# A change to a kernel

A Trainium2 kernel in raw Bass. Each change is traced through the code before it is run; then its result is given, and at the end why.

## The inputs

From the reference program:

~~~python
kernel_name = 'mk_gnn_preln_d4_gnn_r32_41b06c'
~~~

The reference program's inputs, by name, type and shape:

~~~text
x: float32 [3125, 96]
src: int32 [103125]
dst: int32 [103125]
edge_attr_64: float32 [103125, 64]
edge_weight: float32 [103125]
L1_gnn_W_e: float32 [256, 96]
L1_gnn_b_e: float32 [96]
L1_gnn_W_n: float32 [256, 96]
L1_gnn_b_n: float32 [96]
L2_gnn_W1: float32 [96, 96]
L2_gnn_b1: float32 [96]
L2_gnn_W2: float32 [96, 96]
L2_gnn_b2: float32 [96]
L2_gnn_gn1_w: float32 [96]
L2_gnn_gn1_b: float32 [96]
L2_gnn_gn1_a: float32 [96]
L2_gnn_gn2_w: float32 [96]
L2_gnn_gn2_b: float32 [96]
L2_gnn_gn2_a: float32 [96]
L3_gnn_W1: float32 [96, 96]
L3_gnn_b1: float32 [96]
L3_gnn_W2: float32 [96, 96]
L3_gnn_b2: float32 [96]
~~~

## The kernel

This version passes the check below. Parts that the changes do not touch are left out, as marked.

~~~python
# ... lines 1 to 7 stand in the diff
P = 128
N, D, E, DE = 3125, 96, 103125, 64
NT = -(-N // P)
NP = NT * P
LAST = N - (NT - 1) * P
ET = 896
EG = ET // P
WIN = 8
NW = NP // WIN
# ... lines 17 to 23 stand in the diff
ETC = TCLAMP + 16
K_STEPS, ALPHA, BETA = 10, 0.1, 0.9
THETA = BETA ** K_STEPS + ALPHA * sum(BETA ** i for i in range(K_STEPS))
LN_EPS = 1e-5
USCALE = 64.0
RING = 5
EVAC0 = 7
LOSCALE = 2048.0
class Scope:
    def __init__(self, nc, ctx, stage):
        self.nc, self.ctx, self.stage = nc, ctx, stage
    def sb(self, name, shape, dt):
        return self.ctx.enter_context(self.nc.sbuf_tensor(f"{self.stage}_{name}", shape, dt))
    def ps(self, name, shape, dt=F32):
        return self.ctx.enter_context(self.nc.psum_tensor(f"{self.stage}_{name}", shape, dt))
    def sem(self, name):
        return self.ctx.enter_context(self.nc.semaphore(f"{self.stage}_{name}"))
class Chain:
    def __init__(self, eng, sem):
        self.eng, self.sem, self.n = eng, sem, 0
    def __call__(self, ins):
# ... lines 45 to 56 stand in the diff
        rowno = m.sb("rowno", [P, P], F32)
        colno = m.sb("colno", [P, P], F32)
        ident = m.sb("ident", [P, P], F32)
        ones = m.sb("ones", [P, P], F32)
        spread = m.sb("spread", [P, 2, EG, P], F32)
        up = m.sb("up", [P, ET], F32)
        down = m.sb("down", [P, ET], F32)
        low = m.sb("low", [P, QG], F32)
        high = m.sb("high", [P, QG], F32)
        below = m.sb("below", [P, ET], F32)
        touch = m.sb("touch", [P, ET], F32)
        tileI = rowsI[:, :, :].rearrange("p c e -> p (c e)")[:, 0:ETC]
        left = spread[:, 0, :, :].rearrange("p c e -> p (c e)")[:, 0:ETC]
        r1 = m.sb("r1", [P, QG], F32)
        r2 = m.sb("r2", [P, QG], F32)
        bounds = m.sb("bounds", [P, QG, 2], F32)
        boundsI = m.sb("boundsI", [P, QG, 2], I32)
        bc = m.ps("bc", [P, 4, 512])
        s_in = [m.sem(f"edges_loaded{i}") for i in range(4)]
# ... lines 76 to 81 stand in the diff
        block = ctx.enter_context(nc.Block())
        @block.sync
        def _(sp):
            sp.dma_start(rowsI[:, :, :], dst_rows.rearrange("(c p) e -> p c e", p=P)).then_inc(s_in[0], 16)
# ... lines 86 to 94 stand in the diff
                           allow_small_or_imprecise_dtypes=True).then_inc(s_iota, 1)
            nc.gpsimd.iota(rowno[:, :], pattern=[[0, P]], base=0, channel_multiplier=1,
                           allow_small_or_imprecise_dtypes=True).then_inc(s_iota, 1)
            nc.gpsimd.iota(up[:, :], pattern=[[1, ET]], base=1, channel_multiplier=0,
                           allow_small_or_imprecise_dtypes=True).then_inc(s_iota, 1)
            nc.gpsimd.iota(down[:, :], pattern=[[-1, ET]], base=ET, channel_multiplier=0,
                           allow_small_or_imprecise_dtypes=True).then_inc(s_iota, 1)
            nc.gpsimd.iota(low[:, 0:QG - 1], pattern=[[WIN * P, QG - 1]], base=0, channel_multiplier=WIN,
                           allow_small_or_imprecise_dtypes=True).then_inc(s_iota, 1)
            nc.gpsimd.iota(high[:, 0:QG - 1], pattern=[[WIN * P, QG - 1]], base=WIN, channel_multiplier=WIN,
                           allow_small_or_imprecise_dtypes=True).then_inc(s_iota, 1)
            nc.gpsimd.iota(low[:, QG - 1:QG], pattern=[[0, 1]], base=0, channel_multiplier=P,
                           allow_small_or_imprecise_dtypes=True).then_inc(s_iota, 1)
            nc.gpsimd.iota(high[:, QG - 1:QG], pattern=[[0, 1]], base=P, channel_multiplier=P,
                           allow_small_or_imprecise_dtypes=True).then_inc(s_iota, 1)
        @block.tensor
        def _(pe):
            for b in range(2):
                pe.wait_ge(s_diag, b + 1)
                flat = spread[:, b, :, :].rearrange("p c e -> p (c e)")
                for h in range(2):
                    pe.matmul(bc[:, 2 * b + h, 0:ET // 2], ones[:, :], flat[:, h * ET // 2:(h + 1) * ET // 2],
                              start=True, stop=True).then_inc(s_bc, 1)
        @block.vector
        def _(dve):
            do = Chain(dve, s_v)
            dve.wait_ge(s_iota, 8)
            do(nc.vector.tensor_tensor(ident[:, :], rowno[:, :], colno[:, :], ALU.is_equal))
            do(nc.vector.memset(ones[:, :], 1.0))
            dve.wait_ge(s_in[0], 16)
            do(nc.vector.tensor_reduce(least[:, :], rowsI[:, :, :], AX.X, ALU.min))
            nc.vector.tensor_tensor(spread[:, 0, :, :], ident[:, :].unsqueeze(1).to_broadcast([P, EG, P]),
                                    least[:, :].unsqueeze(2).to_broadcast([P, EG, P]), ALU.mult).then_inc(s_diag, 1)
# ... lines 128 to 133 stand in the diff
                    cols = slice(h * ET // 2, (h + 1) * ET // 2)
                    do(nc.vector.tensor_scalar(below[:, cols], bc[:, h, 0:ET // 2], high[:, q:q + 1], None,
                                               ALU.is_lt))
                    do(nc.vector.scalar_tensor_tensor(touch[:, cols], bc[:, 2 + h, 0:ET // 2], low[:, q:q + 1],
                                                      below[:, cols], ALU.is_ge, ALU.mult))
                do(nc.vector.tensor_tensor(below[:, :], touch[:, :], down[:, :], ALU.mult))
                do(nc.vector.tensor_reduce(r1[:, q:q + 1], below[:, :], AX.X, ALU.max))
                do(nc.vector.tensor_tensor(touch[:, :], touch[:, :], up[:, :], ALU.mult))
                do(nc.vector.tensor_reduce(r2[:, q:q + 1], touch[:, :], AX.X, ALU.max))
# ... lines 143 to 150 stand in the diff
            do(nc.vector.tensor_scalar(tileI, srcI[:, :], 7, None, ALU.logical_shift_right))
            do(nc.vector.tensor_scalar(srcI[:, :], srcI[:, :], P - 1, None, ALU.bitwise_and))
            do(nc.vector.scalar_tensor_tensor(key[:, :], dstI[:, :], float(NT), tileI, ALU.mult, ALU.add))
            do(nc.vector.tensor_copy(smod[:, :], srcI[:, :]))
            dve.wait_ge(s_in[3], 16)
            do(nc.vector.tensor_copy(wpart[:, 0, :], weight[:, :]))
            do(nc.vector.tensor_tensor(left, weight[:, :], wpart[:, 0, :], ALU.subtract))
            do(nc.vector.tensor_copy(wpart[:, 1, :], left))
            do(nc.vector.tensor_tensor(left, left, wpart[:, 1, :], ALU.subtract))
            do(nc.vector.tensor_copy(wpart[:, 2, :], left))
def build_matrices(nc, tab_d, key, smod, wpart, CT, indeg, C_d, W_d):
    with ExitStack() as ctx:
        m = Scope(nc, ctx, "build")
        tab = m.sb("tab", [4, NW // 4, 2], I32)
        colsM = m.sb("colsM", [P, WC, CH], F16)
        colsS = m.sb("colsS", [P, P, CH], F16)
        wbase = m.sb("wbase", [P, NW], F32)
        ident = m.sb("ident16", [P, P], F16)
        rowh = m.sb("rowh", [P, P], F16)
        kw = m.sb("kw", [P, 3, CH], F16)
        M = m.sb("M", [P, 3, WC, CH], BF16)
        S = m.sb("S", [P, 3, 4, P, CH], BF16)
# ... lines 173 to 175 left out
        tp = m.ps("tp", [P, 2, 8, P], F16)
        s_const = m.sem("constants_made")
        s_tab = m.sem("table_loaded")
        s_key = m.sem("window_keys")
        s_hot = m.sem("source_onehots")
# ... lines 181 to 187 left out
        s_tp = m.sem("tile_transposed")
# ... lines 189 to 193 left out
        def _(pool):
            small = dict(allow_small_or_imprecise_dtypes=True)
            for k in range(NT):
                nc.gpsimd.iota(colsM[:, k * WIN:(k + 1) * WIN, :], pattern=[[NT, WIN], [0, CH]], base=k,
                               channel_multiplier=0, **small).then_inc(s_const, 1)
# ... lines 199 to 313 left out
def layernorm_relu(nc, do, act_do, x, out, stat, scratch, eps=LN_EPS):
# ... lines 315 to 325 left out
def propagate(nc, x_in, CT, indeg, x_out_d):
    with ExitStack() as ctx:
# ... lines 328 to 340 left out
        acc = m.ps("acc", [P, RING, 512])
# ... lines 342 to 349 left out
        s_acc = m.sem("products_done")
# ... lines 351 to 411 left out
        def _(act):
# ... lines 413 to 417 left out
            def step(nxt, n):
                for k in range(NT + 1):
                    if k < NT:
                        act.wait_ge(s_acc, n + k + 1)
                        nc.scalar.activation(lo[:, k % RING, :], acc[:, k % RING, D:2 * D], ACT.Copy,
                                             scale=1.0 / LOSCALE).then_inc(s_lo, 1)
                        if nxt is not None:
                            act.wait_ge(s_new, n + k + 1)
                            nc.scalar.activation(U[:, nxt, k, 0, :], v[:, k % RING, :], ACT.Copy).then_inc(s_hi, 1)
                    if k >= 1 and nxt is not None:
                        act.wait_ge(s_d, n + k)
                        nc.scalar.activation(U[:, nxt, k - 1, 1, :], d[:, (k - 1) % RING, :], ACT.Copy,
                                             scale=LOSCALE).then_inc(s_u, 1)
# ... lines 431 to 436 left out
        def _(pe):
            pe.sem_inc(s_lo, RING)
            pe.sem_inc(s_s, RING)
            pe.wait_ge(s_one, 1)
            for k in range(NT):
                for t in range(NT):
                    mm = pe.matmul(deg[:, k:k + 1], CT[:, t, k * P:(k + 1) * P], one[:, :],
                                   start=(t == 0), stop=(t == NT - 1))
            mm.then_inc(s_deg, 1)
            def step(cur, n):
                for k in range(NT):
                    pe.wait_ge(s_lo, n + k + 1)
                    pe.wait_ge(s_s, n + k + 1)
                    for t in range(NT):
                        if k == 0:
                            pe.wait_ge(s_u, n + t + 1)
                        mm = pe.matmul(acc[:, k % RING, 0:2 * D], CT[:, t, k * P:(k + 1) * P],
                                       U[:, cur, t, :, :].rearrange("p a f -> p (a f)"),
                                       start=(t == 0), stop=(t == NT - 1))
                    mm.then_inc(s_acc, 1)
            with pe.Fori(0, K_STEPS - 2, 2) as i:
                for b in range(2):
# ... lines 459 to 471 stand in the diff
        Pn = m.sb("Pn", [P, NT, D2], F32)
        Qf = m.sb("Qf", [P, NT, D2], F32)
        tp = m.ps("tp", [P, 2, 512])
        prod = m.ps("prod", [P, 2, 512])
        s_x = m.sem("x_loaded")
        s_w = m.sem("weights_loaded")
        s_c = m.sem("iotas_made")
# ... lines 479 to 483 left out
        s_tp = m.sem("h_turned")
        s_hT = m.sem("turned_h_out")
# ... lines 486 to 491 left out
        def _(sp):
            sp.dma_start(x[:, :, :], x_in.rearrange("(k p) f -> p k f", p=P)).then_inc(s_x, 16)
            for i, (w, b) in enumerate(((We, be), (Wn, bn))):
                sp.dma_start(W[:, 0, i * D:(i + 1) * D], w[0:D, :]).then_inc(s_w, 16)
                sp.dma_start(W[:, 1, i * D:(i + 1) * D], w[D:2 * D, :]).then_inc(s_w, 16)
                sp.dma_start(bias[:, i * D:(i + 1) * D],
                             b.rearrange("(o f) -> o f", o=1).to_broadcast([P, D])).then_inc(s_w, 16)
            sp.wait_ge(s_P, NT)
            sp.dma_start(P_d.rearrange("(k p) f -> p k f", p=P), Pn[:, :, :]).then_inc(s_st, 16)
            sp.wait_ge(s_st, 16)
        @block.gpsimd
        def _(pool):
            nc.gpsimd.iota(colno[:, :], pattern=[[1, P]], base=0, channel_multiplier=0,
                           allow_small_or_imprecise_dtypes=True).then_inc(s_c, 1)
            nc.gpsimd.iota(rowno[:, :], pattern=[[0, P]], base=0, channel_multiplier=1,
                           allow_small_or_imprecise_dtypes=True).then_inc(s_c, 1)
        @block.vector
        def _(dve):
            do = Chain(dve, s_v)
            def root():
                dve.sem_inc(s_var, 1)
                dve.wait_ge(s_root, 1)
            dve.wait_ge(s_c, 2)
            nc.vector.tensor_tensor(ident[:, :], rowno[:, :], colno[:, :], ALU.is_equal).then_inc(s_id, 1)
            dve.wait_ge(s_x, 16)
            layernorm_relu(nc, do, root, x[:, :, :], h[:, :, :], stat, Qf[:, :, 0:D])
            dve.sem_inc(s_h, 1)
            do(nc.vector.tensor_tensor(x[:, :, :], x[:, :, :], h[:, :, :], ALU.add))
            dve.wait_ge(s_w, 96)
            for k in range(NT):
                dve.wait_ge(s_P, k + 1)
                nc.vector.tensor_tensor(Qf[:, k, :], prod[:, k % 2, D2:2 * D2], bias[:, :], ALU.add).then_inc(s_Q, 1)
# ... lines 524 to 530 left out
        def _(act):
            act.wait_ge(s_var, 1)
            nc.scalar.sqrt(stat[:, 2, :], stat[:, 1, :]).then_inc(s_root, 1)
            for k in range(NT):
                act.wait_ge(s_tp, k + 1)
                nc.scalar.activation(hT[:, k % 2, :], tp[0:D, k % 2, 0:P], ACT.Copy).then_inc(s_hT, 1)
                act.wait_ge(s_pr, k + 1)
                nc.scalar.activation(Pn[:, k, :], prod[:, k % 2, 0:D2], ACT.Copy).then_inc(s_P, 1)
        @block.tensor
        def _(pe):
# ... lines 541 to 543 left out
            for k in range(NT + 1):
                if k < NT:
                    if k >= 2:
                        pe.wait_ge(s_hT, k - 1)
                    pe.transpose(tp[0:D, k % 2, 0:P], h[:, k, :], ident[:, :]).then_inc(s_tp, 1)
                if k >= 1:
                    pe.wait_ge(s_hT, k)
                    if k >= 3:
# ... lines 552 to 601 stand in the diff
        s_abs = m.sem("magnitudes_made")
        s_e = m.sem("exponentials_made")
        s_l = m.sem("logarithms_made")
# ... lines 605 to 619 stand in the diff
            sp.dma_start(tab[:, :, :], tab_d[(QG - 1) * P:(QG - 1) * P + NT, :].rearrange("(o q) b -> o q b", o=1)).then_inc(s_tab, 16)
            sp.dma_start(dstI[:, :], dst_cols).then_inc(s_dst, 16)
            sp.dma_start(ew[:, :], w_cols).then_inc(s_ew, 16)
# ... lines 623 to 740 stand in the diff
            do(nc.vector.reciprocal(cnt, cnt))
            do(nc.vector.tensor_tensor(agg[:, :, 0:D], agg[:, :, 0:D], cnt.unsqueeze(2).to_broadcast([P, NT, D]), ALU.mult))
            nc.vector.tensor_tensor(x[:, :, :], x[:, :, :], agg[:, :, 0:D], ALU.add).then_inc(s_fin, 1)
# ... lines 744 to 856 stand in the diff
        C = m.sb("C", [P, NT, NT, P], F16)
        x = m.sb("x", [P, NT, D], F32)
        h = m.sb("h", [P, NT, D], F32)
        cv = m.sb("cv", [P, NT, D], F32)
        U = m.sb("U", [P, NT, 3, D], BF16)
        ident = m.sb("ident", [P, P], F32)
# ... lines 863 to 872 left out
        tp = m.ps("tp", [P, 2, 512])
        acc = m.ps("acc", [P, 4, 512])
# ... lines 875 to 878 left out
        s_c = m.sem("iotas_made")
# ... lines 880 to 885 left out
        s_tp = m.sem("h_turned")
        s_hT = m.sem("turned_h_out")
# ... lines 888 to 892 left out
        s_acc = m.sem("aggregates_done")
# ... lines 894 to 904 left out
        def _(sp):
            sp.dma_start(x[:, :, :], x_in.rearrange("(k p) f -> p k f", p=P)).then_inc(s_x, 16)
# ... lines 907 to 1030 left out
    holder, last, uses, loads = [None] * slots, [None] * slots, [], []
# ... lines 1032 to 1038 left out
        last[s] = u
        uses.append((j, s, not hit))
    return uses, loads
def weighted_gcn(nc, x_in, W_d, wdeg, layers, out):
    RW = 12
    orders = (list(range(NT)), list(range(NT))[::-1])
    uses, loads = stream_plan(orders, RW)
    with ExitStack() as ctx:
# ... lines 1047 to 1050 left out
        V = m.sb("V", [P, NT, D], F32)
        ident = m.sb("ident", [P, P], F32)
        colno = m.sb("colno", [P, P], F32)
        W = m.sb("W", [D, 2, D], F32)
        bias = m.sb("bias", [P, 2, D], F32)
# ... lines 1056 to 1060 left out
        tp = m.ps("tp", [P, 2, 512])
        acc = m.ps("acc", [P, 4, 512])
# ... lines 1063 to 1065 left out
        s_c = m.sem("iotas_made")
# ... lines 1067 to 1070 left out
        s_tp = m.sem("h_turned")
        s_hT = m.sem("turned_h_out")
        s_pr = m.sem("hV_done")
        s_V = m.sem("scaled_made")
        s_acc = m.sem("aggregates_done")
        s_o = m.sem("conv_tiles_made")
        s_exp = m.sem("exponentials_wanted")
        s_e = m.sem("exponentials_made")
# ... lines 1079 to 1102 left out
        def _(dve):
# ... lines 1104 to 1140 left out
            dve.sem_inc(s_exp, 1)
            do(nc.vector.tensor_tensor(x[:, :, :], x[:, :, :], h[:, :, :], ALU.add))
            dve.wait_ge(s_e, 1)
            do(nc.vector.tensor_reduce(tot, V[:, :, :], AX.X, ALU.add))
            dve.sem_inc(s_exp, 1)
            dve.wait_ge(s_e, 2)
            nc.vector.tensor_tensor(x[:, :, :], x[:, :, :], stat[:, 2, :].unsqueeze(2).to_broadcast([P, NT, D]),
                                    ALU.subtract).then_inc(s_fin, 1)
        @block.scalar
        def _(act):
# ... lines 1151 to 1154 left out
            for i in range(NL):
                for k in range(NT):
                    act.wait_ge(s_tp, i * NT + k + 1)
                    nc.scalar.activation(hT[:, k % 2, :], tp[0:D, k % 2, 0:P], ACT.Copy).then_inc(s_hT, 1)
            act.wait_ge(s_exp, 1)
            nc.scalar.activation(V[:, :, :], h[:, :, :], ACT.Exp).then_inc(s_e, 1)
            act.wait_ge(s_exp, 2)
            nc.scalar.activation(stat[:, 2, :], stat[:, 1, :], ACT.Ln).then_inc(s_e, 1)
        @block.tensor
        def _(pe):
            pe.wait_ge(s_par, 16 * 2 * NL)
            seen = {}
            for i in range(NL):
                base = i * NT
                pe.wait_ge(s_h, i + 1)
                for k in range(NT):
                    if k >= 2:
                        pe.wait_ge(s_V, base + k - 1)
                    pe.transpose(tp[0:D, k % 2, 0:P], h[:, k, :], ident[:, :]).then_inc(s_tp, 1)
                    pe.wait_ge(s_hT, base + k + 1)
                    pe.matmul(tp[:, k % 2, P:P + D], hT[:, k % 2, :], W[:, i, :], start=True, stop=True).then_inc(s_pr, 1)
                for n in range(NT):
# ... lines 1177 to 1182 left out
                    for k in range(NT):
                        if n == 0:
                            pe.wait_ge(s_V, base + k + 1)
                        mm = pe.matmul(acc[:, n % 4, 0:D], ring[:, s, k, :], V[:, k, :],
                                       start=(k == 0), stop=(k == NT - 1))
                    mm.then_inc(s_acc, 1)
def gnn(nc, x, src_cols, dst_cols, dst_rows, attr, w_cols, We, be, Wn, bn, W1, b1, W2, b2,
        g1w, g1b, g1a, g2w, g2b, g2a, V1, c1, V2, c2, out):
# ... lines 1191 to 1196 stand in the diff
        o = Scope(nc, outer, "all6")
        indeg = o.sb("indeg", [P, NT * 5], F32)
        CT = o.sb("CT", [P, NT, NP], F16)
        with ExitStack() as ctx:
            m = Scope(nc, ctx, "all7")
# ... lines 1202 to 1214 stand in the diff
           L2_gnn_W1, L2_gnn_b1, L2_gnn_W2, L2_gnn_b2, L2_gnn_gn1_w, L2_gnn_gn1_b, L2_gnn_gn1_a,
           L2_gnn_gn2_w, L2_gnn_gn2_b, L2_gnn_gn2_a, L3_gnn_W1, L3_gnn_b1, L3_gnn_W2, L3_gnn_b2):
    import numpy as np
# ... lines 1218 to 1224 left out
    def columns(a):
        return np.ascontiguousarray(a.reshape(ET, P)[:ETC].T)
    dst_p = padded(dst, ET * P, NO_NODE)
    arrays = {
        "x": padded(x, NP),
# ... lines 1230 to 1249 left out
~~~

## The check

Each version is built for the chip and then run in the instruction-level simulator with its race detector on. The run must end, and the outputs must be finite and agree with the reference within bounds. A version can fail by a data race, a semaphore race, a deadlock, NaN or inf, wrong values, a read of memory that it has not written, or a refusal by the build. The simulator fills memory that was never written with NaN and refuses most reads of bytes that still belong to an earlier tile.

## Change 1, to the kernel above

~~~diff
--- before.py
+++ after.py
@@ -1,7 +1,8 @@
 from contextlib import ExitStack
 import concourse.bass as bass
 from concourse import mybir
-F32, F16, BF16, I32 = mybir.dt.float32, mybir.dt.float16, mybir.dt.bfloat16, mybir.dt.int32
+F32, F16, BF16 = mybir.dt.float32, mybir.dt.float16, mybir.dt.bfloat16
+I32, I16 = mybir.dt.int32, mybir.dt.int16
 ALU = mybir.AluOpType
 ACT = mybir.ActivationFunctionType
 AX = mybir.AxisListType
@@ -17,7 +18,7 @@
 WPT = P // WIN
 WC = WIN * NT
 CH = 4
-ECH = 6
+SE = 6
 NO_NODE = 4000
 QG = 5
 TCLAMP = -(-E // P)
@@ -45,12 +46,13 @@
         self.n += 1
         ins.then_inc(self.sem, 1)
         self.eng.wait_ge(self.sem, self.n)
-def edge_ranges(nc, src_cols, dst_cols, dst_rows, w_cols, tab_d, key, smod, wpart):
+def edge_ranges(nc, src_cols, dst_cols, dst_rows, w_cols, tab_d, row_d, key, smod, wpart):
     with ExitStack() as ctx:
         m = Scope(nc, ctx, "ranges")
         srcI = m.sb("srcI", [P, ETC], I32)
         dstI = m.sb("dstI", [P, ETC], I32)
         rowsI = m.sb("rowsI", [P, EG, P], I32)
+        rows16 = m.sb("rows16", [P, EG, P], I16)
         weight = m.sb("weight", [P, ETC], F32)
         least = m.sb("least", [P, EG], F32)
         most = m.sb("most", [P, EG], F32)
@@ -76,6 +78,7 @@
         s_iota = m.sem("iotas_made")
         s_diag = m.sem("diagonals_made")
         s_bc = m.sem("bounds_broadcast")
+        s_r16 = m.sem("small_targets_made")
         s_bounds = m.sem("bounds_made")
         s_tab = m.sem("bounds_stored")
         s_v = m.sem("ranges_dve_chain")
@@ -86,9 +89,11 @@
             sp.dma_start(srcI[:, :], src_cols).then_inc(s_in[1], 16)
             sp.dma_start(dstI[:, :], dst_cols).then_inc(s_in[2], 16)
             sp.dma_start(weight[:, :], w_cols).then_inc(s_in[3], 16)
+            sp.wait_ge(s_r16, 1)
+            sp.dma_start(row_d.rearrange("o (c p e) -> p (o c) e", p=P, e=P), rows16[:, :, :]).then_inc(s_tab, 16)
             sp.wait_ge(s_bounds, 1)
             sp.dma_start(tab_d.rearrange("(q p) b -> p q b", p=P), boundsI[:, :, :]).then_inc(s_tab, 16)
-            sp.wait_ge(s_tab, 16)
+            sp.wait_ge(s_tab, 32)
         @block.gpsimd
         def _(pool):
             nc.gpsimd.iota(colno[:, :], pattern=[[1, P]], base=0, channel_multiplier=0,
@@ -128,6 +133,8 @@
             do(nc.vector.tensor_reduce(most[:, :], rowsI[:, :, :], AX.X, ALU.max))
             nc.vector.tensor_tensor(spread[:, 1, :, :], ident[:, :].unsqueeze(1).to_broadcast([P, EG, P]),
                                     most[:, :].unsqueeze(2).to_broadcast([P, EG, P]), ALU.mult).then_inc(s_diag, 1)
+            do(nc.vector.tensor_copy(rows16[:, :, :], rowsI[:, :, :]))
+            dve.sem_inc(s_r16, 1)
             dve.wait_ge(s_bc, 4)
             for q in range(QG):
                 for h in range(2):
@@ -143,8 +150,6 @@
             do(nc.vector.tensor_scalar(bounds[:, :, 0], r1[:, :], -1.0, float(ET), ALU.mult, ALU.add))
             do(nc.vector.tensor_scalar(bounds[:, :, 0], bounds[:, :, 0], float(TCLAMP), None, ALU.min))
             do(nc.vector.scalar_tensor_tensor(bounds[:, :, 1], bounds[:, :, 0], 1.0, r2[:, :], ALU.add, ALU.max))
-            do(nc.vector.scalar_tensor_tensor(bounds[:, QG - 1:QG, 1], bounds[:, QG - 1:QG, 0], float(ECH + 1),
-                                              r2[:, QG - 1:QG], ALU.add, ALU.max))
             nc.vector.tensor_copy(boundsI[:, :, :], bounds[:, :, :]).then_inc(s_bounds, 1)
             dve.wait_ge(s_in[1], 16)
             dve.wait_ge(s_in[2], 16)
@@ -459,13 +464,15 @@
                     step(b, i * NT + b * NT)
             step(0, (K_STEPS - 2) * NT)
             step(1, (K_STEPS - 1) * NT)
-def node_terms(nc, x_in, We, be, Wn, bn, P_d, x, Q3, ident, colno):
+def node_terms(nc, x_in, We, be, Wn, bn, P_d, x, Q3):
     D2 = 2 * D
     with ExitStack() as ctx:
         m = Scope(nc, ctx, "terms1")
         h = m.sb("h", [P, NT, D], F32)
         stat = m.sb("stat", [P, 3, NT], F32)
         rowno = m.sb("rowno", [P, P], F32)
+        colno = m.sb("colno", [P, P], F32)
+        ident = m.sb("ident", [P, P], F32)
         W = m.sb("W", [D, 2, D2], F32)
         bias = m.sb("bias", [P, D2], F32)
         hT = m.sb("hT", [D, 2, P], F32)
@@ -552,50 +559,45 @@
                         pe.wait_ge(s_Q, k - 2)
                     pe.matmul(prod[:, (k - 1) % 2, 0:2 * D2], hT[:, (k - 1) % 2, :],
                               W[:, :, :].rearrange("p s f -> p (s f)"), start=True, stop=True).then_inc(s_pr, 1)
-def gated_edges(nc, x_in, src_cols, dst_cols, w_cols, attr, We, be, Wn, bn, tab_d, P_d, x_out_d, wdeg):
+def gated_edges(nc, x_in, src_cols, dst_cols, w_cols, attr, We, be, Wn, bn, tab_d, row_d, P_d, x_out_d, wdeg):
     D2 = 2 * D
     with ExitStack() as ctx:
         m = Scope(nc, ctx, "layer1")
         x = m.sb("x", [P, NT, D], F32)
         Q3 = m.sb("Q3", [P, NT, 3, D2], BF16)
-        ident = m.sb("ident", [P, P], F32)
-        colno = m.sb("colno", [P, P], F32)
+        node_terms(nc, x_in, We, be, Wn, bn, P_d, x, Q3)
         agg = m.sb("agg", [P, NT, D + 2], F32)
-        node_terms(nc, x_in, We, be, Wn, bn, P_d, x, Q3, ident, colno)
-        srcs = m.sb("srcs", [P, 3, 2], I32)
         dstF = m.sb("dstF", [P, ETC], F32)
         dstI = m.sb("dstI", [P, ETC], I32)
         ew = m.sb("ew", [P, ETC], F32)
         tab = m.sb("tab", [1, NT, 2], I32)
-        jbase = m.sb("jbase", [P, NT], F32)
+        nodes = m.sb("nodes", [P, NP], F32)
+        nodeno = m.sb("nodeno", [P, NT], F32)
         Wa = m.sb("Wa", [DE, D2], F32)
-        zero = m.sb("zero", [P, P], BF16)
-        rel = m.sb("rel", [P, ECH], F32)
         count = m.sb("count", [P, NT], F32)
-        at = m.sb("at", [DE, 3, 2 * P], F32)
-        R = m.sb("R", [P, 3, 2, D2], F32)
-        hot = m.sb("hot", [P, 3, 2, P], F32)
-        hotT = m.sb("hotT", [P, 3, 2, P], BF16)
-        z = m.sb("z", [P, 3, 2, D2], F32)
-        y = m.sb("y", [P, 3, 2, D2], F32)
-        G = m.sb("G", [P, 3, 2, D + 2], F32)
-        zp = m.ps("zp", [P, 3, 512])
-        tp = m.ps("tp", [P, 512])
-        acc = m.ps("acc", [P, 512])
+        srcs = m.sb("srcs", [P, 2, SE], I32)
+        at = m.sb("at", [DE, 2, SE * P], F32)
+        rows = m.sb("rows", [P, 2, SE * P], I16)
+        R = m.sb("R", [P, 2, SE, D2], F32)
+        hot = m.sb("hot", [P, 2, SE, P], F32)
+        hotT = m.sb("hotT", [P, 2, SE, P], BF16)
+        z = m.sb("z", [P, 2, SE, D2], F32)
+        y = m.sb("y", [P, 2, SE, D2], F32)
+        G = m.sb("G", [P, 2, SE, D + 2], F32)
+        zp = [m.ps(f"zp{h}", [P, SE // 2, 512]) for h in range(2)]
+        acc = [m.ps(f"acc{h}", [P, 512]) for h in range(2)]
         s_c = m.sem("constants_made")
         s_tab = m.sem("ranges_loaded")
         s_dst = m.sem("targets_loaded")
         s_w = m.sem("weights_loaded")
         s_ew = m.sem("edge_weights_loaded")
-        s_at = [m.sem(f"attributes_loaded{k}") for k in range(3)]
-        s_ix = [m.sem(f"sources_loaded{k}") for k in range(3)]
-        s_R = [m.sem(f"source_terms_gathered{k}") for k in range(3)]
-        s_gs = m.sem("gathers_begun")
-        s_begun = m.sem("loads_begun")
-        s_rel = m.sem("relative_targets_made")
+        s_at = [m.sem(f"attributes_loaded{h}") for h in range(2)]
+        s_rows = [m.sem(f"target_rows_loaded{h}") for h in range(2)]
+        s_ix = [m.sem(f"sources_loaded{h}") for h in range(2)]
+        s_R = [m.sem(f"source_terms_gathered{h}") for h in range(2)]
+        s_taken = m.sem("waits_taken")
         s_hot = m.sem("onehots_made")
-        s_tp = m.sem("onehots_turned")
-        s_hT = m.sem("turned_onehots_out")
+        s_hT = m.sem("turned_onehots_made")
         s_att = m.sem("attribute_products_done")
         s_z = m.sem("z_summed")
         s_add = m.sem("z_out")
@@ -605,15 +607,15 @@
         s_ms = m.sem("gate_log_and_message_made")
         s_g = m.sem("gates_made")
         s_G = m.sem("gated_messages_made")
-        s_seg = m.sem("pair_aggregated")
-        s_agg = m.sem("node_tile_out")
+        s_seg = m.sem("step_aggregated")
+        s_acc = m.sem("sums_accumulated")
         s_v = m.sem("dve_chain")
         s_st = m.sem("x_stored")
         s_fin = m.sem("x_updated")
         block = ctx.enter_context(nc.Block())
         def ranges(eng, j):
             t0 = eng.value_load(tab[0:1, bass.ds(j, 1), 0:1], min_val=0, max_val=TCLAMP)
-            end = eng.value_load(tab[0:1, bass.ds(j, 1), 1:2], min_val=ECH + 1, max_val=TCLAMP + ECH + 1)
+            end = eng.value_load(tab[0:1, bass.ds(j, 1), 1:2], min_val=1, max_val=TCLAMP + 1)
             return t0, end
         @block.sync
         def _(sp):
@@ -623,118 +625,130 @@
             sp.dma_start(Wa[:, 0:D], We[2 * D:, :]).then_inc(s_w, 16)
             sp.dma_start(Wa[:, D:], Wn[2 * D:, :]).then_inc(s_w, 16)
             sp.wait_ge(s_tab, 16)
-            n = sp.alloc_register("sp_pairs")
+            n = sp.alloc_register("sp_steps")
             sp.reg_mov(n, 0)
-            def chunk(t):
-                c = sp.snap(n)
-                for k in range(3):
-                    sp.wait_ge(s_add, c + k + 1)
-                    sp.sem_inc(s_begun, 1)
-                    sp.dma_start(srcs[:, k, :], src_cols[:, bass.ds(t + 2 * k, 2)]).then_inc(s_ix[k], 16)
-                    sp.wait_ge(s_att, c + k + 1)
-                    sp.dma_start(at[:, k, :], attr[:, bass.ds(t * P + 2 * k * P, 2 * P)]).then_inc(s_at[k], 16)
-                sp.reg_add(n, n, 3)
             with sp.Fori(0, NT) as j:
                 t0, end = ranges(sp, j)
-                with sp.Fori(t0, end, ECH) as t:
-                    chunk(t)
+                with sp.Fori(t0, end, 2 * SE) as t:
+                    p = sp.snap(n)
+                    for h in range(2):
+                        first = t + h * SE
+                        sp.wait_ge(s_hT, p + h + 1)
+                        sp.sem_inc(s_taken, 1)
+                        sp.dma_start(rows[:, h, :], row_d[:, bass.ds(first * P, SE * P)].to_broadcast([P, SE * P])).then_inc(s_rows[h], 16)
+                        sp.wait_ge(s_att, p + h + 1)
+                        sp.sem_inc(s_taken, 1)
+                        sp.dma_start(at[:, h, :], attr[:, bass.ds(first * P, SE * P)]).then_inc(s_at[h], 16)
+                        sp.wait_ge(s_add, p + h + 1)
+                        sp.sem_inc(s_taken, 1)
+                        sp.dma_start(srcs[:, h, :], src_cols[:, bass.ds(first, SE)]).then_inc(s_ix[h], 16)
+                    sp.reg_add(n, n, 2)
             sp.wait_ge(s_fin, 1)
             sp.dma_start(x_out_d.rearrange("(k p) f -> p k f", p=P), x[:, :, :]).then_inc(s_st, 16)
             sp.wait_ge(s_st, 16)
         @block.gpsimd
         def _(pool):
-            nc.gpsimd.iota(jbase[:, :], pattern=[[P, NT]], base=0, channel_multiplier=0,
+            nc.gpsimd.iota(nodes[:, :], pattern=[[1, NP]], base=0, channel_multiplier=0,
                            allow_small_or_imprecise_dtypes=True).then_inc(s_c, 1)
-            nc.gpsimd.memset(zero[:, :], 0.0).then_inc(s_c, 1)
-            nc.gpsimd.memset(G[:, :, :, D + 1:D + 2], 1.0).then_inc(s_c, 1)
+            nc.gpsimd.iota(nodeno[:, :], pattern=[[P, NT]], base=0, channel_multiplier=1,
+                           allow_small_or_imprecise_dtypes=True).then_inc(s_c, 1)
             pool.wait_ge(s_tab, 16)
-            n = pool.alloc_register("pool_chunks")
-            pool.reg_mov(n, 0)
+            loads = pool.alloc_register("pool_loads")
+            pool.reg_mov(loads, 0)
             with pool.Fori(0, NT) as j:
                 t0, end = ranges(pool, j)
-                with pool.Fori(t0, end, ECH):
-                    pool.reg_add(n, n, 16)
-                    c = pool.snap(n)
-                    for k in range(3):
-                        pool.wait_ge(s_ix[k], c)
-                        pool.sem_inc(s_gs, 1)
-                        for u in range(2):
+                with pool.Fori(t0, end, 2 * SE):
+                    pool.reg_add(loads, loads, 16)
+                    loaded = pool.snap(loads)
+                    for h in range(2):
+                        pool.wait_ge(s_ix[h], loaded)
+                        pool.sem_inc(s_taken, 1)
+                        for u in range(SE):
                             nc.gpsimd.indirect_dma_start(
-                                R[:, k, u, :], None, P_d,
-                                bass.IndirectOffsetOnAxis(ap=srcs[:, k, u:u + 1], axis=0)).then_inc(s_R[k], 16)
+                                R[:, h, u, :], None, P_d,
+                                bass.IndirectOffsetOnAxis(ap=srcs[:, h, u:u + 1], axis=0)).then_inc(s_R[h], 16)
         @block.vector
         def _(dve):
             do = Chain(dve, s_v)
-            dve.wait_ge(s_c, 3)
+            nc.vector.memset(agg[:, :, :], 0.0).then_inc(s_c, 1)
+            nc.vector.memset(z[:, 1, :, :], 0.0).then_inc(s_c, 1)
+            nc.vector.memset(y[:, 1, :, :], 0.0).then_inc(s_c, 1)
+            nc.vector.memset(hot[:, :, :, :], 0.0).then_inc(s_c, 1)
+            nc.vector.memset(G[:, :, :, :], 0.0).then_inc(s_c, 1)
+            dve.wait_ge(s_c, 7)
+            nc.vector.memset(G[:, :, :, D + 1:D + 2], 1.0).then_inc(s_c, 1)
             dve.wait_ge(s_dst, 16)
             do(nc.vector.tensor_copy(dstF[:, :], dstI[:, :]))
+            dve.wait_ge(s_c, 8)
             dve.wait_ge(s_ew, 16)
             dve.wait_ge(s_tab, 16)
-            n = dve.alloc_register("dve_pairs")
+            n = dve.alloc_register("dve_steps")
             dve.reg_mov(n, 0)
+            loads = dve.alloc_register("dve_loads")
+            dve.reg_mov(loads, 0)
             gathered = dve.alloc_register("dve_gathered")
             dve.reg_mov(gathered, 0)
-            def relative(t, j, c):
-                dve.wait_ge(s_hot, c + 1)
-                nc.vector.tensor_scalar(rel[:, :], dstF[:, bass.ds(t, ECH)], jbase[:, bass.ds(j, 1)], None,
-                                        ALU.subtract).then_inc(s_rel, 3)
-                dve.wait_ge(s_rel, c + 3)
-            def onehots(k, t, p):
-                dve.wait_ge(s_seg, p + 1)
-                nc.vector.tensor_copy(G[:, k, :, D:D + 1], ew[:, bass.ds(t + 2 * k, 2)].unsqueeze(2))
-                nc.vector.tensor_tensor(hot[:, k, :, :], colno[:, :].unsqueeze(1).to_broadcast([P, 2, P]),
-                                        rel[:, 2 * k:2 * k + 2].unsqueeze(2).to_broadcast([P, 2, P]),
+            last = dve.alloc_register("dve_last_node_tile")
+            dve.reg_mov(last, 0)
+            def turned(h, j, loaded):
+                dve.wait_ge(s_rows[h], loaded)
+                nc.vector.tensor_scalar(hotT[:, h, :, :].rearrange("p u e -> p (u e)"), rows[:, h, :],
+                                        nodeno[:, bass.ds(j, 1)], None, ALU.is_equal).then_inc(s_hT, 1)
+            def onehots(h, t, j):
+                nc.vector.tensor_copy(G[:, h, :, D:D + 1], ew[:, bass.ds(t + h * SE, SE)].unsqueeze(2))
+                nc.vector.tensor_tensor(hot[:, h, :, :],
+                                        nodes[:, bass.ds(j * P, P)].unsqueeze(1).to_broadcast([P, SE, P]),
+                                        dstF[:, bass.ds(t + h * SE, SE)].unsqueeze(2).to_broadcast([P, SE, P]),
                                         ALU.is_equal).then_inc(s_hot, 1)
-            def add(k, p, c):
+            def add(h, p, arrived):
                 dve.wait_ge(s_z, p + 1)
-                dve.wait_ge(s_R[k], c)
-                nc.vector.tensor_tensor(z[:, k, :, :], zp[:, k, 0:2 * D2].rearrange("p (u f) -> p u f", u=2),
-                                        R[:, k, :, :], ALU.add).then_inc(s_add, 1)
-            def logs(k, p):
-                dve.wait_ge(s_l, p + 1)
-                nc.vector.scalar_tensor_tensor(z[:, k, :, 0:D], z[:, k, :, 0:D], 0.0, y[:, k, :, 0:D],
-                                               ALU.min, ALU.subtract)
-                nc.vector.scalar_tensor_tensor(z[:, k, :, D:], z[:, k, :, D:], 0.0, y[:, k, :, D:],
-                                               ALU.max, ALU.add).then_inc(s_ms, 1)
-            def gated(k, p):
-                dve.wait_ge(s_g, p + 1)
-                nc.vector.tensor_tensor(G[:, k, :, 0:D], y[:, k, :, 0:D], z[:, k, :, D:],
+                dve.wait_ge(s_R[h], arrived)
+                dve.wait_ge(s_G, p + 1)
+                nc.vector.tensor_tensor(z[:, h, :, :].rearrange("p (b u) f -> p b (u f)", b=SE // 2),
+                                        zp[h][:, :, 0:2 * D2],
+                                        R[:, h, :, :].rearrange("p (b u) f -> p b (u f)", b=SE // 2),
+                                        ALU.add).then_inc(s_add, 1)
+            def logs(h, p):
+                dve.wait_ge(s_l, p + 2)
+                nc.vector.scalar_tensor_tensor(z[:, h, :, D:], z[:, h, :, D:], 0.0, y[:, h, :, D:],
+                                               ALU.max, ALU.add)
+                nc.vector.scalar_tensor_tensor(z[:, h, :, 0:D], z[:, h, :, 0:D], 0.0, y[:, h, :, 0:D],
+                                               ALU.min, ALU.subtract).then_inc(s_ms, 1)
+            def gated(h, p):
+                dve.wait_ge(s_g, p + 2)
+                nc.vector.tensor_tensor(G[:, h, :, 0:D], y[:, h, :, 0:D], z[:, h, :, D:],
                                         ALU.mult).then_inc(s_G, 1)
+            def accumulate(h, p, j):
+                dve.wait_ge(s_seg, p + 3)
+                into = agg[:, bass.ds(j, 1), :]
+                nc.vector.tensor_tensor(into, into, acc[h][:, 0:D + 2].unsqueeze(1), ALU.add).then_inc(s_acc, 1)
             with dve.Fori(0, NT) as j:
                 t0, end = ranges(dve, j)
-                a = dve.snap(n)
-                dve.reg_add(gathered, gathered, 32)
-                now = dve.snap(gathered)
-                relative(t0, j, a)
-                for k in range(3):
-                    onehots(k, t0, a + k)
-                    if k >= 1:
-                        add(k - 1, a + (k - 1), now)
-                    if k >= 2:
-                        logs(k - 2, a + (k - 2))
-                        gated(k - 2, a + (k - 2))
-                with dve.Fori(t0 + ECH, end, ECH) as t:
-                    c = dve.snap(n) + 3
-                    before = dve.snap(gathered)
-                    dve.reg_add(gathered, gathered, 32)
-                    now = dve.snap(gathered)
-                    relative(t, j, c)
-                    for k in range(3):
-                        onehots(k, t, c + k)
-                        add((k + 2) % 3, c + (k - 1), before if k == 0 else now)
-                        logs((k + 1) % 3, c + (k - 2))
-                        gated((k + 1) % 3, c + (k - 2))
-                    dve.reg_add(n, n, 3)
-                b = dve.snap(n) + 3
-                add(2, b - 1, dve.snap(gathered))
-                logs(1, b - 2)
-                gated(1, b - 2)
-                logs(2, b - 1)
-                gated(2, b - 1)
-                dve.wait_ge(s_seg, b + 3)
-                nc.vector.tensor_copy(agg[:, bass.ds(j, 1), :], acc[:, 0:D + 2].unsqueeze(1)).then_inc(s_agg, 1)
-                dve.reg_add(n, n, 3)
-            dve.wait_ge(s_agg, NT + 1)
+                with dve.Fori(t0, end, 2 * SE) as t:
+                    p = dve.snap(n)
+                    before = nc.s_assert_within(dve.snap(last), 0, NT - 1,
+                                                skip_runtime_bounds_check_because="zero or a past j of the loop")
+                    dve.reg_add(loads, loads, 16)
+                    loaded = dve.snap(loads)
+                    dve.reg_add(gathered, gathered, 16 * SE)
+                    arrived = dve.snap(gathered)
+                    for h in range(2):
+                        turned(h, j, loaded)
+                    for h in range(2):
+                        add(h, p + h, arrived)
+                        logs(1 - h, p + (h - 1))
+                        accumulate(h, p + (h - 2), before)
+                        onehots(h, t, j)
+                        gated(1 - h, p + (h - 1))
+                    dve.reg_mov(last, j)
+                    dve.reg_add(n, n, 2)
+            end = dve.snap(n)
+            logs(1, end - 1)
+            accumulate(0, end - 2, NT - 1)
+            gated(1, end - 1)
+            dve.wait_ge(s_acc, end + 3)
+            accumulate(1, end - 1, NT - 1)
+            dve.wait_ge(s_acc, end + 4)
             cnt = count[:, :]
             do(nc.vector.tensor_copy(wdeg[:, :], agg[:, :, D]))
             do(nc.vector.tensor_scalar(cnt, agg[:, :, D + 1], 1.0, None, ALU.max))
@@ -744,113 +758,81 @@
         @block.scalar
         def _(act):
             act.preload_act_table_set("natural_log_exp_and_others")
+            act.sem_inc(s_l, 1)
+            act.wait_ge(s_c, 8)
             act.wait_ge(s_tab, 16)
-            n = act.alloc_register("act_pairs")
+            n = act.alloc_register("act_steps")
             act.reg_mov(n, 0)
-            def turned(k, p):
-                act.wait_ge(s_tp, p + 1)
-                nc.scalar.activation(hotT[:, k, :, :], tp[:, 0:2 * P].rearrange("p (u e) -> p u e", u=2),
-                                     ACT.Copy).then_inc(s_hT, 1)
-            def magnitude(k, p):
-                act.wait_ge(s_add, p + 1 + 3)
-                nc.scalar.activation(y[:, k, :, :], z[:, k, :, :], ACT.Abs).then_inc(s_abs, 1)
-            def gates(k, p):
-                act.wait_ge(s_ms, p + 1)
-                nc.scalar.activation(y[:, k, :, 0:D], z[:, k, :, 0:D], ACT.Exp).then_inc(s_g, 1)
-            def softplus(k, p):
+            def gates(h, p):
+                act.wait_ge(s_ms, p + 2)
+                nc.scalar.activation(y[:, h, :, 0:D], z[:, h, :, 0:D], ACT.Exp).then_inc(s_g, 1)
+            def magnitude(h, p):
+                act.wait_ge(s_add, p + 3)
+                nc.scalar.activation(y[:, h, :, :], z[:, h, :, :], ACT.Abs).then_inc(s_abs, 1)
+            def softplus(h, p):
                 act.wait_ge(s_abs, p + 1)
-                nc.scalar.activation(y[:, k, :, :], y[:, k, :, :], ACT.Exp, scale=-1.0).then_inc(s_e, 1)
+                nc.scalar.activation(y[:, h, :, :], y[:, h, :, :], ACT.Exp, scale=-1.0).then_inc(s_e, 1)
                 act.wait_ge(s_e, p + 1)
-                nc.scalar.activation(y[:, k, :, :], y[:, k, :, :], ACT.Ln, bias=1.0).then_inc(s_l, 1)
+                nc.scalar.activation(y[:, h, :, :], y[:, h, :, :], ACT.Ln, bias=1.0).then_inc(s_l, 1)
             with act.Fori(0, NT) as j:
                 t0, end = ranges(act, j)
-                a = act.snap(n)
-                for k in range(3):
-                    turned(k, a + k)
-                    if k >= 1:
-                        magnitude(k - 1, a + (k - 1))
-                    if k >= 2:
-                        gates(k - 2, a + (k - 2))
-                    if k >= 1:
-                        softplus(k - 1, a + (k - 1))
-                with act.Fori(t0 + ECH, end, ECH):
-                    c = act.snap(n) + 3
-                    for k in range(3):
-                        turned(k, c + k)
-                        magnitude((k + 2) % 3, c + (k - 1))
-                        gates((k + 1) % 3, c + (k - 2))
-                        softplus((k + 2) % 3, c + (k - 1))
-                    act.reg_add(n, n, 3)
-                b = act.snap(n) + 3
-                magnitude(2, b - 1)
-                gates(1, b - 2)
-                softplus(2, b - 1)
-                gates(2, b - 1)
-                act.reg_add(n, n, 3)
+                with act.Fori(t0, end, 2 * SE):
+                    p = act.snap(n)
+                    for h in range(2):
+                        magnitude(h, p + h)
+                        gates(1 - h, p + (h - 1))
+                        softplus(h, p + h)
+                    act.reg_add(n, n, 2)
+            gates(1, act.snap(n) - 1)
         @block.tensor
         def _(pe):
-            pe.sem_inc(s_add, 3)
-            pe.sem_inc(s_att, 3)
-            pe.sem_inc(s_seg, 3)
-            pe.sem_inc(s_hT, 1)
-            pe.sem_inc(s_hot, 1)
-            pe.sem_inc(s_agg, 1)
-            pe.wait_ge(s_c, 3)
+            pe.sem_inc(s_add, 2)
+            pe.sem_inc(s_att, 2)
+            pe.sem_inc(s_hT, 2)
+            pe.sem_inc(s_acc, 2)
+            pe.sem_inc(s_hot, 2)
+            pe.sem_inc(s_G, 1)
+            pe.wait_ge(s_c, 8)
             pe.wait_ge(s_w, 32)
             pe.wait_ge(s_tab, 16)
-            n = pe.alloc_register("pe_pairs")
+            n = pe.alloc_register("pe_steps")
             pe.reg_mov(n, 0)
             loads = pe.alloc_register("pe_loads")
             pe.reg_mov(loads, 0)
-            def sums(k, p, c, j):
-                pe.wait_ge(s_hot, p + 2)
-                pe.wait_ge(s_hT, p + 1)
-                for u in range(2):
-                    mm = pe.transpose(tp[:, u * P:(u + 1) * P], hot[:, k, u, :], ident[:, :])
-                mm.then_inc(s_tp, 1)
+            def sums(h, p, loaded, j):
                 pe.wait_ge(s_add, p + 1)
-                pe.wait_ge(s_at[k], c)
-                for u in range(2):
-                    mm = pe.matmul(zp[:, k, u * D2:(u + 1) * D2], at[:, k, u * P:(u + 1) * P], Wa[:, :],
-                                   start=(u == 0), stop=False, skip_group_check=True)
+                pe.wait_ge(s_at[h], loaded)
+                for u in range(SE):
+                    mm = pe.matmul(zp[h][:, u // 2, u % 2 * D2:(u % 2 + 1) * D2], at[:, h, u * P:(u + 1) * P],
+                                   Wa[:, :], start=(u % 2 == 0), stop=False, skip_group_check=True)
                 mm.then_inc(s_att, 1)
-                pe.wait_ge(s_hT, p + 2)
-                for u in range(2):
+                pe.wait_ge(s_hT, p + 3)
+                for u in range(SE):
                     for part in range(3):
-                        mm = pe.matmul(zp[:, k, u * D2:(u + 1) * D2], hotT[:, k, u, :],
+                        mm = pe.matmul(zp[h][:, u // 2, u % 2 * D2:(u % 2 + 1) * D2], hotT[:, h, u, :],
                                        Q3[:, bass.ds(j, 1), part, :].rearrange("p o f -> p (o f)"),
                                        start=False, stop=(part == 2), skip_group_check=True)
                 mm.then_inc(s_z, 1)
-            def aggregate(k, p):
-                pe.wait_ge(s_G, p + 1)
-                for u in range(2):
-                    mm = pe.matmul(acc[:, 0:D + 2], hot[:, k, u, :], G[:, k, u, :],
-                                   start=False, stop=(u == 1), skip_group_check=True)
+            def aggregate(h, p):
+                pe.wait_ge(s_hot, p + 3)
+                pe.wait_ge(s_acc, p + 3)
+                pe.wait_ge(s_G, p + 3)
+                for u in range(SE):
+                    mm = pe.matmul(acc[h][:, 0:D + 2], hot[:, h, u, :], G[:, h, u, :],
+                                   start=(u == 0), stop=(u == SE - 1))
                 mm.then_inc(s_seg, 1)
             with pe.Fori(0, NT) as j:
                 t0, end = ranges(pe, j)
-                pe.wait_ge(s_agg, j + 1)
-                pe.matmul(acc[:, 0:D + 2], zero[:, :], zero[:, 0:D + 2], start=True, stop=False,
-                          skip_group_check=True)
-                a = pe.snap(n)
-                pe.reg_add(loads, loads, 16)
-                l0 = pe.snap(loads)
-                for k in range(3):
-                    sums(k, a + k, l0, j)
-                    if k >= 2:
-                        aggregate(k - 2, a + (k - 2))
-                with pe.Fori(t0 + ECH, end, ECH):
-                    c = pe.snap(n) + 3
+                with pe.Fori(t0, end, 2 * SE):
+                    p = pe.snap(n)
                     pe.reg_add(loads, loads, 16)
-                    lc = pe.snap(loads)
-                    for k in range(3):
-                        sums(k, c + k, lc, j)
-                        aggregate((k + 1) % 3, c + (k - 2))
-                    pe.reg_add(n, n, 3)
-                b = pe.snap(n) + 3
-                aggregate(1, b - 2)
-                aggregate(2, b - 1)
-                pe.reg_add(n, n, 3)
+                    loaded = pe.snap(loads)
+                    for h in range(2):
+                        sums(h, p + h, loaded, j)
+                        aggregate(h, p + (h - 2))
+                    pe.reg_add(n, n, 2)
+            for h in range(2):
+                aggregate(h, pe.snap(n) + (h - 2))
 def residual_gcn(nc, x_in, C_d, layers, x_out_d):
     with ExitStack() as ctx:
         m = Scope(nc, ctx, "layer2")
@@ -1191,6 +1173,7 @@
     tab_d = nc.dram_tensor("range_table", [QG * P, 2], I32, kind="Internal").ap()
     C_d = nc.dram_tensor("C_blocks", [NT, P, NP], F16, kind="Internal").ap()
     W_d = nc.dram_tensor("W_blocks", [NT, P, NP], F32, kind="Internal").ap()
+    row_d = nc.dram_tensor("target_rows", [1, ET * P], I16, kind="Internal").ap()
     P_d = nc.dram_tensor("source_terms", [NP, 2 * D], F32, kind="Internal").ap()
     x1_d, x2_d, x3_d = (nc.dram_tensor(f"x_after_{i}", [NP, D], F32, kind="Internal").ap() for i in range(3))
     with ExitStack() as outer:
@@ -1202,13 +1185,13 @@
             key = m.sb("key", [P, ETC], F32)
             smod = m.sb("smod", [P, ETC], F16)
             wpart = m.sb("wpart", [P, 3, ETC], BF16)
-            edge_ranges(nc, src_cols, dst_cols, dst_rows, w_cols, tab_d, key, smod, wpart)
+            edge_ranges(nc, src_cols, dst_cols, dst_rows, w_cols, tab_d, row_d, key, smod, wpart)
             build_matrices(nc, tab_d, key, smod, wpart, CT, indeg, C_d, W_d)
         propagate(nc, x, CT, indeg, x1_d)
     with ExitStack() as outer:
         o = Scope(nc, outer, "all8")
         wdeg = o.sb("wdeg", [P, NT], F32)
-        gated_edges(nc, x1_d, src_cols, dst_cols, w_cols, attr, We, be, Wn, bn, tab_d, P_d, x2_d, wdeg)
+        gated_edges(nc, x1_d, src_cols, dst_cols, w_cols, attr, We, be, Wn, bn, tab_d, row_d, P_d, x2_d, wdeg)
         residual_gcn(nc, x2_d, C_d, ((W1, b1, g1w, g1b, g1a), (W2, b2, g2w, g2b, g2a)), x3_d)
         weighted_gcn(nc, x3_d, W_d, wdeg, ((V1, c1), (V2, c2)), out)
 def kernel(x, src, dst, edge_attr_64, edge_weight, L1_gnn_W_e, L1_gnn_b_e, L1_gnn_W_n, L1_gnn_b_n,
~~~

### Trace

1. Hunks in order.
 - Constants: `I16` is added and `ECH` becomes `SE = 6`.
 - `edge_ranges`: `rows16` [P,7,128] I16, semaphore `s_r16`, a store to `row_d`, `s_tab` waited to 32, and the override of the last bounds column removed.
 - `node_terms`: `colno` and `ident` become local.
 - `gated_edges`: two slots of six tiles, `zp` 2×3 banks, `acc` 2×1 bank, `agg` accumulated on DVE, `hotT` made by comparison, new semaphores `s_rows`, `s_taken`, `s_acc`.
 - SP, Pool, DVE, ACT and PE loops are rewritten with step 12.
 - `gnn`: new DRAM tensor `row_d` [1, ET*P].

2. Space in `edge_ranges`, bytes per partition. Outer: CT 160000, indeg 500, key 3288, smod 1644, wpart 4932, together 170364. Inner: srcI, dstI, weight 9864; rowsI 3584; least and most 56; four [P,P] F32 2048; spread 7168; up, down, below, touch 14336; low, high, r1, r2 80; bounds pair 80; together 37216. With `rows16` 1792 the sum is 209372. The Trainium skill (SBUF page) gives 224 KiB less 16 KiB, 212992. About 3.6 KB remains, more than padding of small tensors can use.

3. Space in `gated_edges`: x 9600, Q3 28800, agg 9800, dstF/dstI/ew 9864, nodes 12800, tab, nodeno, Wa and count about 1170, srcs 48, at 6144, rows 3072, R 9216, hot 6144, hotT 3072, z and y 18432, G 4704. That is near 123 KB. PSUM is 3+3+1+1 = 8 banks, exactly full; `node_terms` has left its scope by then.

4. Who writes `row_d`? `do(tensor_copy(rows16, rowsI))` waits for completion, then `sem_inc(s_r16, 1)`, then SP stores. The flat index is (c*128+p)*128+e, and `dst_rows` row c*128+p is the same edge tile. Values reach 4000, which fits I16. Merging `(o c)` has o of size 1. Both stores add 16 to `s_tab`, and the only wait is the total, 32. `tileI` overwrites `rowsI` later, behind the chained copy.

5. Table bounds. The end is max(t0+1, r2), with t0 ≤ 806 and end ≤ 807. Padding tiles have least 4000, not below 3200, so r2 ≤ 806. With t ≤ 806 the second half starts at 812 and ends at 818 ≤ ETC = 822; `row_d` reaches 104704 ≤ 114688. Surplus tiles compare full node numbers, so their one-hots are zero and nothing counts twice.

6. `s_c`: Pool gives 2, five DVE memsets give 7, DVE waits 7, then the ones column makes 8. ACT and PE wait 8. Only DVE can give the eighth, so 7 is unambiguous.

7. First trip, p=0. Initial values: s_add 2, s_att 2, s_hT 2, s_acc 2, s_hot 2, s_G 1, s_l 1. SP loads rows[0] (s_hT≥1), at[0], srcs[0], then slot 1. Can DVE raise a seeded semaphore before PE seeds it? `turned` needs rows, loaded after s_hT was seeded. All the other DVE increments of seeded semaphores follow `add`, which needs s_z from PE. The question closes.

8. Still p=0. PE sums(0,0) gives s_z 1. aggregate(0,-2) needs s_hot≥1, s_acc≥1, s_G≥1 and multiplies the zeroed hot[0] by the finite G[0]; s_seg is 1. DVE add(0,0), then logs(1,-1) on zeroed z[1] and y[1] with s_l≥1, then accumulate(0,-2) on s_seg≥1 adds zero to agg[0]. onehots(0) follows. gated(1,-1) needs s_g≥1: ACT magnitude(0,0) on s_add≥3, then gates(1,-1) on s_ms≥1, gives exp(0)=1. G[1] becomes 1·0, s_G 2. PE aggregate(1,-1) needs s_G≥2. Unwritten z[0], y[0] and hotT are not read before being written.

9. Half h=1: add(1,1) on s_z≥2 and s_G≥2; logs(0,0) on s_l≥2 from softplus(0,0); accumulate(1,-1) on s_seg≥2; onehots(1); gated(0,0) on s_g≥2. ACT reaches gates(0,0) after magnitude(1,1), which only needs add(1,1). No cycle appears.

10. Middle trip, slot reuse. rows[h]: SP waits s_hT≥p+h+1, so turned(p+h-2) is complete. at: s_att likewise. srcs and R: s_add≥p+h+1, and that add had waited for `s_R`. hotT[h]: the previous add waited for s_z. zp[h]: PE waits s_add≥p+1, which is add(p-2). hot[h] and G's edge-weight column: onehots follows accumulate, which waited s_seg. z[h] and y[h]: add waits s_G≥p+1, the completion of gated(p-2), and ACT's magnitude follows s_add. Each DMA semaphore is drained before its slot is loaded again; six gathers count 96 per trip.

11. Is the read-modify-write of `agg` ordered between accumulate(0,p-2) and accumulate(1,p-1)? The s_acc wait of aggregate(1,p-1) is ≥p+2 and reaches accumulate(p-3) only. But it also waits s_G≥p+2, raised by gated(1,p-1), issued on DVE after accumulate(0,p-2). The Trainium skill (PSUM page) calls VectorE's queue strict FIFO. That instruction's completion comes after the accumulate's, and the next accumulate waits for the resulting s_seg. The following pair has gated(0,p) in the same role.

12. `before`: both accumulates of a trip belong to the preceding trip, whose j is in `last`. At p=0 it is 0 with zero data. Every j has at least one trip, so NT-1 is right at the end.

13. Last trip, end=n. logs(1,end-1) on s_l≥end+1; PE aggregate(0,end-2) needs s_hot, s_acc and s_G ≥end+1, all reached. gated(1,end-1) needs s_g≥end+1, from ACT's trailing gates. s_acc reaches end+3, then end+4, as waited.

14. PSUM. In each zp bank `start=(u % 2 == 0)` clears the bits, the odd tile's 192 columns then overwrite, and the Q3 products add. As the Trainium skill's PSUM page puts it, a start clears the bank's bits but not its data, so this is sound. DVE reads zp[h] after s_z while PE works in other banks; acc[0] and acc[1] are separate. `add` has one PSUM input; [P,3,384] matches z and R regrouped.

15. Operands. `turned` compares I16 rows with an F32 pointer scalar and writes BF16 0/1 in SBUF. nodeno is p+128j, so hotT is [node, edge] as the matmul needs. The row broadcast is a source with partition step 0, which may repeat. `s_taken` is never waited. Wait expressions such as p-2+3 are positive when complete; an intermediate below zero at p=0 is a builder matter that the code does not settle.

16. Weighing: counts, slots, banks and ranges all close. The riskiest new access is the repeated update of `agg`, closed by `pe.wait_ge(s_G, p + 3)` in `aggregate`. Remaining doubt lies in the builder's treatment of register expressions and the tight `edge_ranges` space. The forecast is a pass.

Verdict before the run: it passes the check (chance of passing: 82 in 100).

### Result

The version passed the check.

## Why change 1 passed

A near version failed with a data race:

~~~text
RaceCondition: Single-core race (core 0)
READ(layer1_z) without proper synchronization with prior op WRITE(layer1_z) which is DVE instruction #3265, but this READ is only synchronized with DVE instructions through #3264.
Prior Instruction I-6911 : DVE TensorScalarPtr out=[dt.float32@layer1_z_set+1248:[[2304, 128], [192, 6], [1, 96]]] in=[dt.float32@layer1_z_set+1248:[[2304, 128], [192, 6], [1, 96]], 0, dt.float32@layer1_y_set+1248:[[2304, 128], [192, 6], [1, 96]]] op0=AluOpType.max reverse0=False op1=AluOpType.add reverse1=False apply_transpose=False is_tensor_scalar_addr=False is_scalar_tensor_tensor=True is_tensor_tensor_scan=False negate_second_output=False 
[cut]
~~~

From that version to this one (the hunks that bear on the fault; 11 others are left out):

~~~diff
--- before.py
+++ after.py
@@ -712,8 +711,8 @@
             def logs(h, p):
                 dve.wait_ge(s_l, p + 2)
+                nc.vector.scalar_tensor_tensor(z[:, h, :, D:], z[:, h, :, D:], 0.0, y[:, h, :, D:],
+                                               ALU.max, ALU.add)
                 nc.vector.scalar_tensor_tensor(z[:, h, :, 0:D], z[:, h, :, 0:D], 0.0, y[:, h, :, 0:D],
                                                ALU.min, ALU.subtract).then_inc(s_ms, 1)
-                nc.vector.scalar_tensor_tensor(z[:, h, :, D:], z[:, h, :, D:], 0.0, y[:, h, :, D:],
-                                               ALU.max, ALU.add)
             def gated(h, p):
                 dve.wait_ge(s_g, p + 2)
~~~

The most delicate place is `logs`. It issues two DVE writes into `z`, and only one of them raises `s_ms`.

`gated` later reads `z[:, h, :, D:]` behind `s_g`. ACT raises `s_g` in `gates` after waiting for `s_ms`. Now the `ALU.max` write of `D:` comes first and the `ALU.min` write carries `.then_inc(s_ms, 1)`. Its completion covers the earlier write too, since the PSUM page of the Trainium skill calls VectorE's queue strict FIFO.

In the near version the `ALU.min` write came first with the increment, and the `ALU.max` write followed with none. The message names DVE #3265, an add/max write at offset 1248 = 1152 + 96. That is slot 1, columns `D:`, so it is the `ALU.max` of `logs(1, ...)`. The read is synchronized only through #3264, likely the `ALU.min`. The reader is not named; it is likely `gated(1, ...)`, whose `s_g` wait reaches the increment on `ALU.min` and no further.

The rule, for two VectorE instructions as in the message: a read needs a wait or an explicit drain that covers the writing instruction, and queue order alone does not count. The new `dve.wait_ge(s_G, p + 1)` in `add` and the three waits in `aggregate` guard other accesses. Their separate effect was not run.

On a chip. No chip run of this version is shown, and a pass in the simulator leaves that open.

The trace in hindsight. The forecast was right. Step 11 carried the verdict: the `s_G` wait of `aggregate(1, p-1)` at p+2, with a seed of 1, reaches `gated(1, p-1)`, which is issued after `accumulate(0, p-2)`, and this recounts correctly. However, steps 8 and 9 used `s_ms` and `s_g` without asking which of the two `logs` writes carries the increment, so the risk that broke the near version was never closed. The result settles the two doubts of step 16: the builder accepts the register expressions that start below zero, and `edge_ranges` fits: of about 212,800 bytes it takes 209372, so about 3,400 bytes are left.

To carry over. When a helper issues two writes on one engine and only one raises the semaphore that leads to the reader, check that the increment sits on the last write, even if the reader runs on the same engine.
